# A change to a kernel

A Trainium2 kernel in raw Bass for eight cores. Each change is traced through the code before it is run; then its result is given, and at the end why.

## The inputs

The reference program's inputs, by name, type and shape, before any split over the cores:

~~~text
x: float32 [32, 512, 512]
cond_1024: float32 [32, 512]
mask_BxS_bk0: bool [32, 512]
L0_cond_ada_w: float32 [512, 1536]
L0_cond_ada_b: float32 [1536]
L0_cond_ssm_w1: float32 [512, 512]
L0_cond_ssm_b1: float32 [512]
L0_cond_ssm_w2: float32 [512, 512]
L0_cond_ssm_b2: float32 [512]
L0_cond_bwd_w1: float32 [512, 512]
L0_cond_bwd_b1: float32 [512]
L0_cond_bwd_w2: float32 [512, 512]
L0_cond_bwd_b2: float32 [512]
L0_cond_ffada_w: float32 [512, 1536]
L0_cond_ffada_b: float32 [1536]
L0_cond_ff_w1: float32 [512, 1024]
L0_cond_ff_b1: float32 [1024]
L0_cond_ff_w2: float32 [1024, 512]
L0_cond_ff_b2: float32 [512]
~~~

## The kernel

This version passes the check below. Parts that the changes do not touch are left out, as marked.

~~~python
from contextlib import ExitStack
import concourse.bass as bass
from concourse import mybir
F32 = mybir.dt.float32
BF16 = mybir.dt.bfloat16
F32R = mybir.dt.float32r
U32 = mybir.dt.uint32
I32 = mybir.dt.int32
ALU = mybir.AluOpType
ACT = mybir.ActivationFunctionType
AX = mybir.AxisListType
CORES = 8
P = 128
EPS = 1e-6
DMA = 16
CAP = 288
def build(nc, x, cond, mask, ada_w, ada_b, ssm_w1, ssm_b1, ssm_w2, ssm_b2, bwd_w1, bwd_b1, bwd_w2, bwd_b2,
          ffada_w, ffada_b, ff_w1, ff_b1, ff_w2, ff_b2, out):
    B, S, D = x.shape
    T = B * S
    C = T // P
    K = D // P
    J = 4
    W = J * P
    N = C // J
    LAST = N - 1
    PER = P // B
    HID = ff_w1.shape[1]
    M = HID // P
    HALF = M // 2
    G = 3
    SLOTS = G * P
    GROUP = [min(P, CAP - P * g) for g in range(G)]
# ... lines 34 to 39 stand in the diff
        def sb(name, shape, dt=F32):
            return ctx.enter_context(nc.sbuf_tensor(name, shape, dt))
        def sem(name):
            return ctx.enter_context(nc.semaphore(name))
        w1_hi, w1_lo = sb("w1_hi", [P, K, HID], F32R), sb("w1_lo", [P, K, HID], F32R)
        w2_hi, w2_lo = sb("w2_hi", [P, M, D], F32R), sb("w2_lo", [P, M, D], F32R)
        with nc.sbuf_tensor("early", [P, 2 * K * D + 2 * D + P], F32) as first:
# ... lines 47 to 50 left out
        xhat = sb("xhat", [P, J, D])
        x_sb = sb("x_sb", [P, 2 * J, D])
        raw = sb("raw", [P, 4, J, D])
        table_a, table_b = sb("table_a", [P, 4, D]), sb("table_b", [P, 4, D])
        scale_a, shift_a, gate_a, b2_a = [table_a[:, i, :] for i in range(4)]
        scale_b, shift_b, gate_b, gate_b2 = [table_b[:, i, :] for i in range(4)]
        with nc.sbuf_tensor("finding", [P, 4 * W], F32) as finding:
# ... lines 58 to 60 left out
        bias_rows = first[0:1, 2 * K * D:2 * K * D + 2 * D]
        biases = first[0:2 * M, 2 * K * D + 2 * D:2 * K * D + 2 * D + P]
# ... lines 63 to 65 left out
        finder = finding[0:J, 3 * SLOTS:3 * SLOTS + P]
# ... lines 67 to 69 left out
        upto, before, ones = halves[:, 0:P], halves[:, P:2 * P], halves[:, 2 * P:3 * P]
        cond_sb, silu_sb = whole[0:B, 0, :], whole[0:B, 1, :]
        siluT = sb("siluT", [P, K, P])
        ident = sb("ident", [P, P])[:, :]
        ones_row, one = sb("ones_row", [1, P]), sb("one", [P, 1])
        b1_all = sb("b1_all", [P, 2 * M])
        b1_b, b1_a = b1_all[:, 0:M], b1_all[:, M:2 * M]
        mask_u8 = sb("mask_u8", [P, C], mask.dtype)
        mask_bf, mask_f = sb("mask_bf", [P, C], BF16), sb("mask_f", [P, C])
        totals = sb("totals", [J, P], BF16)
        col_total, edges, col_no = sb("col_total", [J, 1]), sb("edges", [J, 2]), sb("col_no", [J, 1])
        tallies = sb("tallies", [P, 2], BF16)
        slot_of, place = sb("slot_of", [P, G]), sb("place", [P, G])
        tok_no = sb("tok_no", [P, G], U32)
        unmasked = sb("unmasked", [P, J])
        over_no = sb("over_no", [P, J], U32)
        last_count = sb("last_count", [1, 1])
        counts = sb("counts", [1, 1], I32)
        spare = sb("spare", [P, 1])
        stats, mean_var = sb("stats", [P, J, 6]), sb("mean_var", [P, J, 2])
        var_eps, minus_half, rstd = sb("var_eps", [P, J]), sb("minus_half", [P, J]), sb("rstd", [P, J])
        ps_o = [ctx.enter_context(nc.psum_tensor(f"ps_o{j}", [P, 512], F32)) for j in range(J)]
        ps_h = [ctx.enter_context(nc.psum_tensor(f"ps_h{i}", [P, 512], F32)) for i in range(2)]
        ps_x = [ctx.enter_context(nc.psum_tensor(f"ps_x{i}", [P, 512], F32)) for i in range(2)]
        norm_d = nc.dram_tensor("norm_rows", [P * J, D], F32).ap()
        ssm_d = nc.dram_tensor("ssm_rows", [CAP, D], F32).ap()
        mid_d = nc.dram_tensor("mid_rows", [T, D], F32).ap()
        x_cols = x.rearrange("b s d -> (b s) d").rearrange("(p c) d -> p c d", c=C)
        mid_cols = mid_d.rearrange("(p c) d -> p c d", c=C)
        out_cols = out.rearrange("b s d -> (b s) d").rearrange("(p c) d -> p c d", c=C)
        mask_in, cond_in, rows_in, b1_in, b2_in, ff_b2_in = (
            sem("mask_in"), sem("cond_in"), sem("rows_in"), sem("b1_in"), sem("b2_in"), sem("ff_b2_in"))
        x0_in = [sem(f"x0_in{i}") for i in range(2)]
        x_in = [sem(f"x_in{t}") for t in range(1, N)]
        early_in = [sem(f"early_in{i}") for i in range(4)]
        w1_in, w2_in = [sem(f"w1_in{i}") for i in range(3)], [sem(f"w2_in{i}") for i in range(2)]
        third_in, bias_in = [sem(f"third_in{i}") for i in range(4)], [sem(f"bias_in{i}") for i in range(4)]
        ssm_in = [sem(f"ssm_in{i}") for i in range(4)]
        xa_in, norm_stored = sem("xa_in"), sem("norm_stored")
        xc_in = [sem(f"xc_in{g}") for g in range(G)]
        rows_stored, over_in = sem("rows_stored"), [sem(f"over_in{j}") for j in range(J)]
        out_stored = [sem(f"out_stored{t}") for t in range(N)]
        consts_set, zeros_set, ident_ready, ones_ready = (
            sem("consts_set"), sem("zeros_set"), sem("ident_ready"), sem("ones_ready"))
        silu_done, cond_turned, siluT_ready, b1_turned, b1_ready = (
            sem("silu_done"), sem("cond_turned"), sem("siluT_ready"), sem("b1_turned"), sem("b1_ready"))
        first_done, table_b_set, mods_done, tables_ready, gate_b2_ready, b2_summed = (
            sem("first_done"), sem("table_b_set"), sem("mods_done"), sem("tables_ready"), sem("gate_b2_ready"),
            sem("b2_summed"))
        w1_hi_ready, w1_lo_ready, w2_hi_ready, w2_lo_ready = (
            sem("w1_hi_ready"), sem("w1_lo_ready"), sem("w2_hi_ready"), sem("w2_lo_ready"))
        ring_hi_ready, ring_lo_ready, ring_used = sem("ring_hi_ready"), sem("ring_lo_ready"), sem("ring_used")
        dve_step, waited = sem("dve_step"), sem("waited")
        mask_ready, totals_ps, totals_ready, ranks_ps, col_hot_ready, found_ps, tok_ready = (
            sem("mask_ready"), sem("totals_ps"), sem("totals_ready"), sem("ranks_ps"), sem("col_hot_ready"),
            sem("found_ps"), sem("tok_ready"))
        counts_ready, over_ready, over_zeroed, over_gated = (
# ... lines 127 to 133 stand in the diff
                self.mean_done = sem(f"{tag}_mean_done")
                self.var_ready = sem(f"{tag}_var_ready")
                self.rstd_ready = sem(f"{tag}_rstd_ready")
                self.scaled = sem(f"{tag}_scaled")
                self.xhat_ready = sem(f"{tag}_xhat_ready")
                self.x_turned = sem(f"{tag}_x_turned")
                self.y_hi_ready = sem(f"{tag}_y_hi_ready")
                self.y_lo_ready = sem(f"{tag}_y_lo_ready")
                self.h_summed = sem(f"{tag}_h_summed")
                self.h_hi_ready = sem(f"{tag}_h_hi_ready")
                self.h_lo_ready = sem(f"{tag}_h_lo_ready")
                self.o_summed = sem(f"{tag}_o_summed")
                self.biased = sem(f"{tag}_biased")
                self.gated = sem(f"{tag}_gated")
                self.out_ready = sem(f"{tag}_out_ready")
# ... lines 149 to 151 left out
        def wait_alone(eng, semaphore, value):
            eng.wait_ge(semaphore, value)
            eng.sem_inc(waited, 1)
        def x_tile(t):
            return x_sb[:, J * (t % 2):J * (t % 2) + J, :]
# ... lines 157 to 171 left out
        def ring_raw(i):
            part = [1, 2, 3, 0][i // HALF]
            if i < M:
                return raw[:, part, :, P * (i % HALF):P * (i % HALF) + P]
            return raw[:, part, i % HALF, :]
        xa, xc, over, ssm_rows = raw[:, 0, :, :], raw[:, 0, 0:G, :], raw[:, 1, :, :], raw[:, 2, 0:G, :]
# ... lines 178 to 185 stand in the diff
                             ).then_inc(early_in[i], DMA)
            def w1_columns(w):
                return w.rearrange("(k p) n -> p k n", p=P)
            def w2_rows(w):
                return w.rearrange("(m p) n -> p m n", p=P)
# ... lines 191 to 203 stand in the diff
                sp.dma_start(x_tile(t), x_cols[:, J * t:J * t + J, :]).then_inc(x_in[t - 1], DMA)
            load_x(1)
            sp.dma_start(b2_a, to_all(ssm_b2)).then_inc(b2_in, DMA)
            sp.dma_start(gate_b2, to_all(bwd_b2)).then_inc(b2_in, DMA)
            for i, (to, vec) in enumerate(((gate_b, ffada_b[2 * D:3 * D]), (scale_a, ada_b[D:2 * D]),
                                           (shift_a, ada_b[0:D]), (gate_a, ada_b[2 * D:3 * D]))):
                sp.dma_start(to, to_all(vec)).then_inc(bias_in[i], DMA)
            def load_third(i, w, c):
                sp.dma_start(raw[:, i, :, :], third(w, c)).then_inc(third_in[i], DMA)
            sp.wait_ge(w1_lo_ready, HALF)
# ... lines 214 to 216 left out
            sp.wait_ge(w2_lo_ready, HALF)
# ... lines 218 to 256 left out
            with sp.If(masked > CAP):
                sp.sem_inc(again, 1)
                for r, (first, second) in enumerate((((ssm_w1, bwd_w1), (ssm_w2, bwd_w2)),
# ... lines 260 to 267 left out
                    for t in range(N):
# ... lines 269 to 271 left out
                        of = mid_cols if r else x_cols
                        sp.dma_start(x_tile(0), of[:, J * t:J * t + J, :]).then_inc(again_in, DMA)
                        sp.wait_ge(g_.out_ready, J * s + J)
                        to = out_cols if r else mid_cols
                        sp.dma_start(to[:, J * t:J * t + J, :], x_tile(0)).then_inc(again_stored, DMA)
                sp.wait_ge(again_stored, DMA * 2 * N)
        @block.gpsimd
        def _(pool):
# ... lines 280 to 284 left out
            pool.wait_ge(zeros_set, 1)
            nc.gpsimd.affine_select(out=ident, in_=ident, compare_op=ALU.not_equal, fill=1.0, base=0,
                                    pattern=[[-1, P]], channel_multiplier=1).then_inc(ident_ready, 1)
            count_up(diff, [[1, P]], 0, -1)
# ... lines 289 to 294 stand in the diff
                    nc.gpsimd.tensor_tensor(out=rstd[:, first:end], in0=var_eps[:, first:end],
                                            in1=minus_half[:, first:end], op=ALU.pow).then_inc(pipe.rstd_ready, 1)
            power(b, 0)
            for m in range(M):
# ... lines 299 to 306 left out
            nc.gpsimd.tensor_tensor(b2_a, b2_a, gate_b2, ALU.add).then_inc(b2_summed, 1)
# ... lines 308 to 317 left out
            for i in range(2 * M):
                pool.wait_ge(ring_hi_ready, i + 1)
                if i < M:
                    to, cut = ring_w1(ring_lo, i), ring_w1(ring_hi, i)
                else:
                    to, cut = ring_lo[:, i % RING, :], ring_hi[:, i % RING, :]
                nc.gpsimd.tensor_tensor(to, ring_raw(i), cut.bitcast(F32), ALU.subtract).then_inc(ring_lo_ready, 1)
                if i == M:
                    nc.gpsimd.memset(over, 0.0).then_inc(over_zeroed, 1)
            wait_alone(pool, over_zeroed, 1)
            wait_alone(pool, over_ready, 1)
            wait_alone(pool, rows_stored, G * DMA)
            for j in range(J):
                nc.gpsimd.indirect_dma_start(
                    out=over[:, j, :], out_offset=None, in_=ssm_d[0:CAP, :],
                    in_offset=bass.IndirectOffsetOnAxis(ap=over_no[:, j:j + 1], axis=0),
                    bounds_check=CAP - 1, oob_is_err=False).then_inc(over_in[j], DMA)
            power(b, 3)
            masked = outside(pool)
            with pool.If(masked > CAP):
                for s in range(2 * N):
                    power(g_, s)
# ... lines 340 to 347 stand in the diff
            def cut(to, of):
                return nc.scalar.activation(to, of, ACT.Copy)
            def cut_w1(m):
                cut(w1_cut(w1_hi, m), raw_w1(m)).then_inc(w1_hi_ready, 1)
            def cut_w2(m):
                act.wait_ge(w2_in[m // HALF], DMA)
                cut(w2_hi[:, m, :], raw_w2(m)).then_inc(w2_hi_ready, 1)
            def cut_input(pipe, t, banks=(0, 1, 0, 1), of=ps_x, width=W):
                for k in range(K):
                    act.wait_ge(pipe.x_turned, K * t + k + 1)
                    cut(y_hi[:, k, 0:width], of[banks[k]][:, 0:width]).then_inc(pipe.y_hi_ready, 1)
            def cut_hidden(pipe, s, b1, func, width=W, between=lambda m: None):
                for m in range(M):
                    act.wait_ge(pipe.h_summed, M * s + m + 1)
                    if m >= 2:
                        act.wait_ge(pipe.h_lo_ready, M * s + m - 1)
                    summed = ps_h[m % 2][:, 0:width]
                    nc.scalar.activation(whole[:, m % 2, 0:width], summed, func, bias=b1[:, m:m + 1])
                    nc.scalar.activation(h_hi[:, m, 0:width], summed, func, bias=b1[:, m:m + 1]
# ... lines 367 to 378 stand in the diff
                for i in (2 * m, 2 * m + 1):
                    if i < HALF:
                        act.wait_ge(w1_in[2], DMA)
                        cut_w1(HALF + i)
                    elif i < HALF + M:
                        cut_w2(i - HALF)
            cut_hidden(b, 0, b1_b, ACT.Gelu_apprx_tanh, W, cut_weights)
            cut_input(b, 1)
            cut_hidden(b, 1, b1_b, ACT.Gelu_apprx_tanh)
            load_table(ACT.Gelu)
            def cut_ring(i):
# ... lines 390 to 397 stand in the diff
                cut_ring(i)
            cut_input(a, 0, (0, 1, 0, 1), ps_x, CAP)
            cut_hidden(a, 0, b1_a, ACT.Gelu, CAP, lambda m: cut_ring(m + RING))
            load_table(ACT.Gelu_apprx_tanh)
            cut_ring(M + RING)
            cut_ring(M + RING + 1)
            cut_ring(M + RING + 2)
            for k in range(K):
                act.wait_ge(b.x_turned, K * 2 + k + 1)
                cut(y_hi[:, k, :], ps_x[k % 2][:, :]).then_inc(b.y_hi_ready, 1)
# ... lines 408 to 429 left out
        def _(dve):
            steps = [0]
            def link(ins):
                steps[0] += 1
                ins.then_inc(dve_step, 1)
                dve.wait_ge(dve_step, steps[0])
# ... lines 436 to 438 left out
            def measure(pipe, t, tokens, arrived=None):
                def variance(first, end):
                    dve.wait_ge(pipe.mean_done, J * t + end)
                    nc.vector.tensor_scalar(var_eps[:, first:end], mean_var[:, first:end, 1], EPS, None, ALU.add
                                            ).then_inc(pipe.var_ready, 1)
                for j in range(J + 1):
                    if j < J:
                        if arrived:
                            dve.wait_ge(arrived[j], DMA)
                        nc.vector.bn_stats(stats[:, j, :], tokens[:, j, :]).then_inc(pipe.stats_done, 1)
                    if j:
                        dve.wait_ge(pipe.stats_done, J * t + j)
                        nc.vector.bn_aggr(mean_var[:, j - 1, :], stats[:, j - 1, :]).then_inc(pipe.mean_done, 1)
                    if j == J - 1:
                        variance(0, j)
                    if j == J:
                        variance(j - 1, j)
            def scale(pipe, t, tokens, to, by):
                dve.wait_ge(pipe.mean_done, J * t + J)
                for j in range(J):
                    nc.vector.scalar_tensor_tensor(out=to[:, j, :], in0=tokens[:, j, :], scalar=mean_var[:, j, 0:1],
                                                   in1=by, op0=ALU.subtract, op1=ALU.mult).then_inc(pipe.scaled, 1)
            def normal(pipe, t, to, plus):
                for j in range(J):
                    dve.wait_ge(pipe.rstd_ready, 2 * t + 1 + (j == J - 1))
                    dve.wait_ge(pipe.scaled, J * t + j + 1)
                    nc.vector.scalar_tensor_tensor(out=to[:, j, :], in0=to[:, j, :], scalar=rstd[:, j:j + 1],
                                                   in1=plus, op0=ALU.mult, op1=ALU.add).then_inc(pipe.xhat_ready, 1)
            def low_input(pipe, t, banks=(0, 1, 0, 1), of=ps_x, width=W):
                for k in range(K):
                    dve.wait_ge(pipe.y_hi_ready, K * t + k + 1)
                    nc.vector.tensor_tensor(y_lo[:, k, 0:width], of[banks[k]][:, 0:width],
                                            y_hi[:, k, 0:width].bitcast(F32), ALU.subtract
                                            ).then_inc(pipe.y_lo_ready, 1)
            def low_hidden(pipe, s, between=lambda m: None, width=W):
                for m in range(M):
                    dve.wait_ge(pipe.h_hi_ready, M * s + m + 1)
                    nc.vector.tensor_tensor(h_lo[:, m, 0:width], whole[:, m % 2, 0:width],
# ... lines 477 to 506 stand in the diff
                nc.vector.tensor_copy(mask_bf[:, :], mask_u8[:, :]).then_inc(mask_ready, 1)
                link(nc.vector.tensor_copy(mask_f[:, :], mask_u8[:, :]))
                nc.vector.tensor_scalar(unmasked[:, :], mask_f[:, C - J:C], -NOT_MASKED, NOT_MASKED, ALU.mult, ALU.add)
                nc.vector.tensor_scalar(upto, diff, 0.0, None, ALU.is_ge).then_inc(mask_ready, 1)
                nc.vector.tensor_scalar(before, diff, 0.0, None, ALU.is_gt).then_inc(mask_ready, 1)
                with nc.allow_low_precision("counts up to 16 are exact"):
                    nc.vector.tensor_reduce(tallies[:, 0:1], mask_f[:, 0:C - J], AX.X, ALU.add)
# ... lines 514 to 536 stand in the diff
                found = ps_x[0][:, 0:SLOTS].rearrange("p (g i) -> p g i", g=G)
                slots = slot_of[:, :].rearrange("p (g o) -> p g o", o=1)
                link(nc.vector.tensor_tensor(upto_slot, found[:, :, 0:P - 1], slots.to_broadcast([P, G, P - 1]),
                                             ALU.is_le))
                link(nc.vector.tensor_reduce(place[:, :], upto_slot, AX.X, ALU.add))
# ... lines 542 to 556 stand in the diff
                nc.vector.scalar_tensor_tensor(out=to, in0=summed, scalar=plus, in1=to, op0=ALU.add, op1=ALU.add
                                               ).then_inc(tables_ready, 1)
            def based(t):
                nc.vector.tensor_tensor(x_tile(t), x_tile(t), table_b[:, 3:4, :].to_broadcast([P, J, D]), ALU.add
                                        ).then_inc(b.biased, 1)
            def gate_sub(t, j, summed, part=slice(0, D)):
                nc.vector.tensor_tensor(summed, summed, gate_b[:, part], ALU.mult).then_inc(b.gated, 1)
            def add_sub(t, j, summed, part=slice(0, D), more=0):
                dve.wait_ge(b.gated, J * t + j + 1 + more)
                to = x_tile(t)[:, j, part]
                nc.vector.tensor_tensor(to, summed, to, ALU.add).then_inc(b.out_ready, 1)
            def gate_tile(t):
                dve.wait_ge(b.biased, t + 1)
                dve.wait_ge(b.o_summed, t + 1)
                for j in range(J):
                    gate_sub(t, j, ps_o[j][:, :])
# ... lines 573 to 591 stand in the diff
            scale(a, 0, xa, xa, scale_a)
            low_input(b, 1)
            normal(a, 0, xa, shift_a)
            gate_tile(0)
            low_hidden(b, 1)
            based(1)
            dve.wait_ge(x_in[1], DMA)
            measure(b, 2, x_tile(2))
            scale(b, 2, x_tile(2), xhat, scale_b)
            low_input(a, 0, (0, 1, 0, 1), ps_x, CAP)
            normal(b, 2, xhat, shift_b)
# ... lines 603 to 611 stand in the diff
            dve.wait_ge(b2_summed, 1)
            for g in range(G):
# ... lines 614 to 632 stand in the diff
            normal(b, 3, xhat, shift_b)
            based(2)
            low_input(b, 3)
            gate_tile(2)
# ... lines 637 to 648 left out
            with dve.If(masked > CAP):
                dve.wait_ge(again, 1)
                for r in range(2):
# ... lines 652 to 659 left out
                    for t in range(N):
# ... lines 661 to 669 left out
                        for j in range(J):
# ... lines 671 to 679 left out
                            else:
# ... lines 681 to 686 left out
                                nc.vector.scalar_tensor_tensor(
                                    out=tokens[:, j, :], in0=ps_o[j][:, :], scalar=mask_f[:, J * t + j:J * t + j + 1],
                                    in1=tokens[:, j, :], op0=ALU.mult, op1=ALU.add).then_inc(g_.out_ready, 1)
                dve.wait_ge(again_in, DMA)
        @block.tensor
        def _(pe):
            def idle_matmuls(n):
                for _ in range(n):
                    nc.tensor.matmul(ps_h[0][:, 0:P], ident, ident, start=True, stop=True)
            pe.wait_ge(ident_ready, 1)
            idle_matmuls(4)
            pe.wait_ge(silu_done, 1)
# ... lines 699 to 709 stand in the diff
                        pe.wait_ge(early_in[2 * i + k // 2], DMA)
                    last = nc.tensor.matmul(ps_x[i][:, :], siluT[:, k, :], early[:, i, k, :], start=False,
# ... lines 712 to 717 stand in the diff
                for k in range(K):
                    last = nc.tensor.transpose(ps_o[k][:, P * j:P * j + P], xhat[:, j, P * k:P * k + P], ident)
                    if j == J - 1:
                        last.then_inc(b.x_turned, 1)
            def modulation(i, to):
                pe.wait_ge(third_in[i], DMA)
                for k in range(K):
                    last = nc.tensor.matmul(to[:, :], siluT[:, k, :], raw[:, i, k, :], start=(k == 0),
                                            stop=(k == K - 1))
                last.then_inc(mods_done, 1)
            def turn_chunk(pipe, t, k):
                if k == 0:
                    pe.wait_ge(pipe.xhat_ready, J * t + J)
                if k >= 2:
                    pe.wait_ge(pipe.y_lo_ready, K * t + k - 1)
                for j in range(J):
                    last = nc.tensor.transpose(ps_x[k % 2][:, P * j:P * j + P], xhat[:, j, P * k:P * k + P], ident)
                last.then_inc(pipe.x_turned, 1)
# ... lines 736 to 745 left out
            def layer1(pipe, s, between=lambda m: None):
                for m in range(M):
                    if m >= 2:
                        pe.wait_ge(pipe.h_hi_ready, M * s + m - 1)
                    if pipe is b and s == 0:
                        pe.wait_ge(w1_lo_ready, m + 1)
                    for k in range(K):
                        if m == 0:
                            pe.wait_ge(pipe.y_lo_ready, K * s + k + 1)
                        cut_hi, cut_lo = w1_hi[:, k, P * m:P * m + P], w1_lo[:, k, P * m:P * m + P]
                        to, hi, lo = ps_h[m % 2][:, :], y_hi[:, k, :], y_lo[:, k, :]
                        nc.tensor.matmul(to, cut_hi, hi, start=(k == 0), stop=False)
                        nc.tensor.matmul(to, cut_hi, lo, start=False, stop=False)
                        last = nc.tensor.matmul(to, cut_lo, hi, start=False, stop=(k == K - 1))
                    last.then_inc(pipe.h_summed, 1)
                    between(m)
            def add_products(j, m, to, part=slice(0, D)):
                hi, lo = h_hi[:, m, P * j:P * j + P], h_lo[:, m, P * j:P * j + P]
# ... lines 764 to 770 stand in the diff
                    pe.wait_ge(pipe.h_lo_ready, M * s + m + 1)
                    for j in range(J):
# ... lines 773 to 811 stand in the diff
            for m in range(M):
                if m >= 2:
                    pe.wait_ge(a.h_hi_ready, m - 1)
                pe.wait_ge(ring_lo_ready, m + 1)
                cut_hi, cut_lo = ring_w1(ring_hi, m), ring_w1(ring_lo, m)
                for k in range(K):
                    if m == 0:
                        pe.wait_ge(a.y_lo_ready, k + 1)
                    to, hi, lo = ps_h[m % 2][:, 0:CAP], y_hi[:, k, 0:CAP], y_lo[:, k, 0:CAP]
                    nc.tensor.matmul(to, cut_hi[:, k, :], hi, start=(k == 0), stop=False)
# ... lines 822 to 830 stand in the diff
                cut_hi, cut_lo = ring_hi[:, (M + m) % RING, :], ring_lo[:, (M + m) % RING, :]
                for g in range(G):
                    n = GROUP[g]
                    hi, lo, to = h_hi[:, m, P * g:P * g + n], h_lo[:, m, P * g:P * g + n], ps_o[g][0:n, :]
                    nc.tensor.matmul(to, hi, cut_hi, start=(m == 0), stop=False)
                    nc.tensor.matmul(to, hi, cut_lo, start=False, stop=False)
                    last = nc.tensor.matmul(to, lo, cut_hi, start=False, stop=(m == M - 1))
                last.then_inc(a.o_summed if m == M - 1 else ring_used, 1)
                if m in TURN_AFTER:
# ... lines 840 to 846 stand in the diff
                for m in range(M):
                    if j == 0:
                        pe.wait_ge(b.h_lo_ready, M * LAST + m + 1)
                    last = add_products(j, m, ps_o[j][:, :])
# ... lines 851 to 870 left out
def kernel(**inputs):
# ... lines 872 to 874 left out
    x, mask = np.asarray(inputs['x']), np.asarray(inputs['mask_BxS_bk0'])
    rows, length, features = x.shape
# ... lines 877 to 891 left out
    for core in range(CORES):
# ... lines 893 to 895 left out
~~~

## The check

Each version is built for the chip and then run in the instruction-level simulator with its race detector on. The run must end, and the outputs must be finite and agree with the reference within bounds. A version can fail by a data race, a semaphore race, a deadlock, NaN or inf, wrong values, a read of memory that it has not written, or a refusal by the build. The simulator fills memory that was never written with NaN and refuses most reads of bytes that still belong to an earlier tile. The race detector takes semaphore waits and drains, with what follows from them, as order. Queue order serves between TensorE's matmuls and transposes, except in the row-tile case below; on another engine it does not order a compute instruction's write after an earlier compute instruction's read, whatever the distance. It also counts as data races, when nothing orders them, two engines on one PSUM bank and 32-partition quadrant, reads included; two matmuls from different row tiles of one tiling mode into one bank and quadrant; and two Pool instructions in which different Q7 cores both read or both write the same 16 partitions, the cores being counted from each operand's start partition. A wait on an engine's compute instruction covers its earlier compute instructions. Most reads of SBUF or PSUM bytes last written under another tensor's name are refused, padding included.

## Change 1, to the kernel above

~~~diff
--- before.py
+++ after.py
@@ -34,6 +34,8 @@
     RING = 3
     NOT_MASKED = float(4 * T)
     TURN_AFTER = [2, 3, 4, 5]
+    LATE_TURN_AFTER = [3, 4, 5, 6]
+    GATE_AFTER, ADD_AFTER = [0, 2, 4, 5], [1, 3, 4, 6]
     assert HID == 2 * D and K == HALF == J and C == N * J and P % B == 0 and SLOTS - P < CAP <= SLOTS <= W
     ctx = ExitStack()
     with ctx:
@@ -127,7 +129,7 @@
             sem("counts_ready"), sem("over_ready"), sem("over_zeroed"), sem("over_gated"))
         again, again_raw, again_hi, again_lo, again_in, again_stored = (
             sem("again"), sem("again_raw"), sem("again_hi"), sem("again_lo"), sem("again_in"), sem("again_stored"))
-        centred, x3_fixed = sem("centred"), sem("x3_fixed")
+        plus_one, x3_fixed = sem("plus_one"), sem("x3_fixed")
         class Pipe:
             def __init__(self, tag):
                 self.stats_done = sem(f"{tag}_stats_done")
@@ -178,8 +180,6 @@
         @block.sync
         def _(sp):
             sp.dma_start(bias_rows[0:1, :], ffada_b[0:2 * D].rearrange("(o d) -> o d", o=1)).then_inc(rows_in, DMA)
-            for i in range(2):
-                sp.dma_start(x_sb[:, 2 * i:2 * i + 2, :], x_cols[:, 2 * i:2 * i + 2, :]).then_inc(x0_in[i], DMA)
             for i in range(4):
                 c, k = (1, 0)[i // 2], K // 2 * (i % 2)
                 sp.dma_start(early[:, i // 2, k:k + K // 2, :], third(ffada_w, c)[:, k:k + K // 2, :]
@@ -191,13 +191,7 @@
             for i in range(2):
                 sp.dma_start(raw[:, 0, :, 2 * P * i:2 * P * i + 2 * P],
                              w1_columns(ff_w1[:, 2 * P * i:2 * P * i + 2 * P])).then_inc(w1_in[i], DMA)
-            with nc.allow_non_contiguous_dma(reason="rows of 512 bytes"):
-                sp.dma_start(biases[0:M, :], ff_b1.rearrange("(m p) -> m p", p=P)).then_inc(b1_in, DMA)
-                sp.dma_start(biases[M:M + HALF, :], ssm_b1.rearrange("(m p) -> m p", p=P)).then_inc(b1_in, DMA)
-                sp.dma_start(biases[M + HALF:2 * M, :], bwd_b1.rearrange("(m p) -> m p", p=P)).then_inc(b1_in, DMA)
             sp.dma_start(raw[:, 1, :, :], w1_columns(ff_w1[:, D:HID])).then_inc(w1_in[2], DMA)
-            sp.dma_start(mask_u8[:, :], mask.rearrange("b s -> (b s)").rearrange("(p c) -> p c", c=C)
-                         ).then_inc(mask_in, DMA)
             sp.dma_start(raw[:, 2, :, :], w2_rows(ff_w2[0:D, :])).then_inc(w2_in[0], DMA)
             sp.dma_start(raw[:, 3, :, :], w2_rows(ff_w2[D:HID, :])).then_inc(w2_in[1], DMA)
             def load_x(t):
@@ -289,6 +283,9 @@
             count_up(slot_no, [[1, SLOTS]], 0, 0)
             count_up(col_no[:, :], [[0, 1]], 0, 1)
             count_up(slot_of[:, :], [[P, G]], 0, 1)
+            pool.wait_ge(rows_in, DMA)
+            nc.gpsimd.tensor_scalar(bias_rows[0:1, D:2 * D], bias_rows[0:1, D:2 * D], 1.0, None, ALU.add
+                                    ).then_inc(plus_one, 1)
             def power(pipe, t):
                 for i, (first, end) in enumerate(((0, J - 1), (J - 1, J))):
                     pool.wait_ge(pipe.var_ready, 2 * t + i + 1)
@@ -340,8 +337,16 @@
         @block.scalar
         def _(act):
             act.dma_start(cond_sb, cond).then_inc(cond_in, DMA)
+            act.dma_start(mask_u8[:, :], mask.rearrange("b s -> (b s)").rearrange("(p c) -> p c", c=C)
+                          ).then_inc(mask_in, DMA)
+            for i in range(2):
+                act.dma_start(x_sb[:, 2 * i:2 * i + 2, :], x_cols[:, 2 * i:2 * i + 2, :]).then_inc(x0_in[i], DMA)
             act.wait_ge(cond_in, DMA)
             nc.scalar.activation(silu_sb, cond_sb, ACT.Silu).then_inc(silu_done, 1)
+            with nc.allow_non_contiguous_dma(reason="rows of 512 bytes"):
+                act.dma_start(biases[0:M, :], ff_b1.rearrange("(m p) -> m p", p=P)).then_inc(b1_in, DMA)
+                act.dma_start(biases[M:M + HALF, :], ssm_b1.rearrange("(m p) -> m p", p=P)).then_inc(b1_in, DMA)
+                act.dma_start(biases[M + HALF:2 * M, :], bwd_b1.rearrange("(m p) -> m p", p=P)).then_inc(b1_in, DMA)
             def load_table(func):
                 act.wait_ge(consts_set, 1)
                 nc.scalar.activation(spare[:, :], minus_half[:, 0:1], func)
@@ -367,12 +372,16 @@
                                          ).then_inc(pipe.h_hi_ready, 1)
                     between(m)
             load_table(ACT.Gelu_apprx_tanh)
-            for m in range(HALF):
-                act.wait_ge(w1_in[m // 2], DMA)
-                cut_w1(m)
+            act.wait_ge(w1_in[0], DMA)
+            cut_w1(0)
+            cut_w1(1)
             cut_input(b, 0, range(K), ps_o)
+            act.wait_ge(w1_in[1], DMA)
+            cut_w1(2)
+            cut_w1(3)
+            act.wait_ge(b.scaled, J)
+            cut(scale_b, ps_x[0][:, :]).then_inc(table_b_set, 1)
             act.wait_ge(b.xhat_ready, J)
-            nc.scalar.activation(scale_b, ps_x[0][:, :], ACT.Identity, bias=one[:, 0:1]).then_inc(table_b_set, 1)
             cut(shift_b, ps_x[1][:, :]).then_inc(table_b_set, 1)
             act.wait_ge(b1_ready, 1)
             def cut_weights(m):
@@ -390,8 +399,10 @@
                 act.wait_ge(ssm_in[i // HALF], DMA)
                 if i < RING:
                     act.wait_ge(tok_ready, 1)
+                elif i - RING < M:
+                    act.wait_ge(a.h_summed, i - RING + 1)
                 else:
-                    act.wait_ge(ring_used, i - RING + 1)
+                    act.wait_ge(ring_used, i - RING - M + 1)
                 to = ring_w1(ring_hi, i) if i < M else ring_hi[:, i % RING, :]
                 cut(to, ring_raw(i)).then_inc(ring_hi_ready, 1)
             for i in range(RING):
@@ -477,30 +488,6 @@
                                             h_hi[:, m, 0:width].bitcast(F32), ALU.subtract
                                             ).then_inc(pipe.h_lo_ready, 1)
                     between(m)
-            dve.wait_ge(cond_turned, 1)
-            nc.vector.tensor_copy(
-                siluT[:, :, :].rearrange("p k (b q) -> p (k b) q", q=PER),
-                ps_h[0][:, 0:K * B].rearrange("p (n o) -> p n o", o=1).to_broadcast([P, K * B, PER])
-            ).then_inc(siluT_ready, 1)
-            measure(b, 0, x_tile(0), [x0_in[j // 2] for j in range(J)])
-            for j in range(J):
-                dve.wait_ge(b.mean_done, j + 1)
-                dve.wait_ge(b.rstd_ready, 1 + (j == J - 1))
-                nc.vector.tensor_scalar(xhat[:, j, :], x_tile(0)[:, j, :], mean_var[:, j, 0:1], rstd[:, j:j + 1],
-                                        ALU.subtract, ALU.mult).then_inc(centred, 1)
-            dve.wait_ge(first_done, 1)
-            for j in range(J):
-                dve.wait_ge(centred, j + 1)
-                nc.vector.scalar_tensor_tensor(out=xhat[:, j, :], in0=ps_x[0][:, :], scalar=1.0, in1=xhat[:, j, :],
-                                               op0=ALU.add, op1=ALU.mult).then_inc(b.scaled, 1)
-            dve.wait_ge(first_done, 2)
-            for j in range(J):
-                dve.wait_ge(b.scaled, j + 1)
-                nc.vector.tensor_tensor(xhat[:, j, :], ps_x[1][:, :], xhat[:, j, :], ALU.add
-                                        ).then_inc(b.xhat_ready, 1)
-            dve.wait_ge(b1_turned, 1)
-            nc.vector.tensor_copy(b1_all[:, :], ps_h[1][:, 0:2 * M]).then_inc(b1_ready, 1)
-            low_input(b, 0, range(K), ps_o)
             def find_1():
                 dve.wait_ge(mask_in, DMA)
                 dve.wait_ge(consts_set, 5)
@@ -514,23 +501,23 @@
                     nc.vector.tensor_reduce(tallies[:, 1:2], mask_f[:, C - J:C], AX.X, ALU.add).then_inc(mask_ready, 1)
             def find_2():
                 dve.wait_ge(totals_ps, 1)
-                nc.vector.tensor_copy(totals[:, :], ps_x[0][0:J, 0:P]).then_inc(totals_ready, 1)
-                link(nc.vector.tensor_copy(col_total[:, :], ps_x[0][0:J, 0:1]))
-                nc.vector.tensor_copy(last_count[:, :], ps_x[1][0:1, P + 1:P + 2])
-                link(nc.vector.tensor_copy(spare[0:1, :], ps_x[1][0:1, P:P + 1]))
+                nc.vector.tensor_copy(totals[:, :], ps_h[1][0:J, 0:P]).then_inc(totals_ready, 1)
+                link(nc.vector.tensor_copy(col_total[:, :], ps_h[1][0:J, 0:1]))
+                nc.vector.tensor_copy(last_count[:, :], ps_h[1][0:1, P + 1:P + 2])
+                link(nc.vector.tensor_copy(spare[0:1, :], ps_h[1][0:1, P:P + 1]))
                 nc.vector.scalar_tensor_tensor(out=counts[0:1, 0:1], in0=spare[0:1, :], scalar=float(T),
                                                in1=last_count[:, :], op0=ALU.mult, op1=ALU.add
                                                ).then_inc(counts_ready, 1)
             def find_3():
                 dve.wait_ge(ranks_ps, 1)
-                nc.vector.tensor_copy(finder[:, 0:P - 1], ps_x[0][0:J, P:2 * P - 1])
-                link(nc.vector.tensor_copy(edges[:, 1:2], ps_x[0][0:J, 2 * P - 1:2 * P]))
+                nc.vector.tensor_copy(finder[:, 0:P - 1], ps_h[1][0:J, 2 * P:3 * P - 1])
+                link(nc.vector.tensor_copy(edges[:, 1:2], ps_h[1][0:J, 3 * P - 1:3 * P]))
                 nc.vector.tensor_copy(finder[:, P - 1:P], col_no[:, :])
                 nc.vector.tensor_tensor(edges[:, 0:1], edges[:, 1:2], col_total[:, :], ALU.subtract)
                 link(nc.vector.tensor_scalar(in_col, slot_no, edges[:, 1:2], None, ALU.is_lt))
                 nc.vector.scalar_tensor_tensor(out=col_hot, in0=slot_no, scalar=edges[:, 0:1], in1=in_col,
                                                op0=ALU.is_ge, op1=ALU.mult).then_inc(col_hot_ready, 1)
-                nc.vector.tensor_tensor(over_no[:, :], ps_x[1][:, 0:J], unmasked[:, :], ALU.add
+                nc.vector.tensor_tensor(over_no[:, :], ps_h[1][:, 3 * P:3 * P + J], unmasked[:, :], ALU.add
                                         ).then_inc(over_ready, 1)
             def find_4():
                 dve.wait_ge(found_ps, 1)
@@ -542,15 +529,33 @@
                 nc.vector.scalar_tensor_tensor(out=tok_no[:, :], in0=place[:, :], scalar=float(J),
                                                in1=found[:, :, P - 1], op0=ALU.mult, op1=ALU.add
                                                ).then_inc(tok_ready, 1)
+            find_1()
+            dve.wait_ge(cond_turned, 1)
+            nc.vector.tensor_copy(
+                siluT[:, :, :].rearrange("p k (b q) -> p (k b) q", q=PER),
+                ps_h[0][:, 0:K * B].rearrange("p (n o) -> p n o", o=1).to_broadcast([P, K * B, PER])
+            ).then_inc(siluT_ready, 1)
+            find_2()
+            find_3()
+            measure(b, 0, x_tile(0), [x0_in[j // 2] for j in range(J)])
+            dve.wait_ge(first_done, 1)
+            scale(b, 0, x_tile(0), xhat, ps_x[0][:, :])
+            dve.wait_ge(first_done, 2)
+            normal(b, 0, xhat, ps_x[1][:, :])
+            dve.wait_ge(b1_turned, 1)
+            nc.vector.tensor_copy(b1_all[:, :], ps_h[1][:, 0:2 * M]).then_inc(b1_ready, 1)
+            low_input(b, 0, range(K), ps_o)
             def between_0(m):
-                if m == 0:
-                    find_1()
-                if m == 2:
-                    find_2()
+                if m == 1:
+                    find_4()
                 if m == 4:
-                    find_3()
+                    dve.wait_ge(x_in[0], DMA)
+                    measure(b, 1, x_tile(1))
+                if m == 5:
+                    dve.wait_ge(table_b_set, 2)
+                    scale(b, 1, x_tile(1), xhat, scale_b)
                 if m == 6:
-                    find_4()
+                    normal(b, 1, xhat, shift_b)
             def add_bias(i, to, summed, plus=0.0):
                 dve.wait_ge(bias_in[i], DMA)
                 dve.wait_ge(mods_done, i + 1)
@@ -573,19 +578,15 @@
                 for j in range(J):
                     add_sub(t, j, ps_o[j][:, :])
             low_hidden(b, 0, between_0)
-            dve.wait_ge(x_in[0], DMA)
-            measure(b, 1, x_tile(1))
-            add_bias(0, gate_b, ps_x[0][:, :])
-            scale(b, 1, x_tile(1), xhat, scale_b)
-            add_bias(1, scale_a, ps_x[1][:, :], 1.0)
-            normal(b, 1, xhat, shift_b)
-            add_bias(2, shift_a, ps_h[0][:, :])
+            add_bias(0, gate_b, ps_o[0][:, :])
+            add_bias(1, scale_a, ps_o[1][:, :], 1.0)
             dve.wait_ge(ff_b2_in, DMA)
             dve.wait_ge(tables_ready, 1)
             nc.vector.tensor_tensor(gate_b2, gate_b2, gate_b, ALU.mult).then_inc(gate_b2_ready, 1)
-            add_bias(3, gate_a, ps_h[1][:, :])
+            add_bias(2, shift_a, ps_x[0][:, :])
             dve.wait_ge(gate_b2_ready, 1)
             based(0)
+            add_bias(3, gate_a, ps_x[1][:, :])
             dve.wait_ge(xa_in, DMA)
             measure(a, 0, xa)
             dve.wait_ge(tables_ready, 3)
@@ -603,9 +604,10 @@
             dve.wait_ge(b.biased, 2)
             dve.wait_ge(b.o_summed, 2)
             def between_a(m):
-                if m < J:
-                    gate_sub(1, m, ps_o[m][:, :])
-                    add_sub(1, m, ps_o[m][:, :])
+                if m in GATE_AFTER:
+                    gate_sub(1, GATE_AFTER.index(m), ps_o[GATE_AFTER.index(m)][:, :])
+                if m in ADD_AFTER:
+                    add_sub(1, ADD_AFTER.index(m), ps_o[ADD_AFTER.index(m)][:, :])
             low_hidden(a, 0, between_a, CAP)
             low_input(b, 2)
             dve.wait_ge(a.o_summed, 1)
@@ -614,19 +616,28 @@
                 n = GROUP[g]
                 nc.vector.tensor_tensor(ssm_rows[0:n, g, :], ps_o[g][0:n, :], b2_a[0:n, :], ALU.add
                                         ).then_inc(a.out_ready, 1)
-            def add_ssm():
-                for j in range(J):
-                    dve.wait_ge(over_in[j], DMA)
-                nc.vector.tensor_tensor(over, over, table_a[:, 2:3, :].to_broadcast([P, J, D]), ALU.mult
-                                        ).then_inc(over_gated, 1)
-                dve.wait_ge(x_in[2], DMA)
-                dve.wait_ge(over_gated, 1)
-                nc.vector.tensor_tensor(x_tile(3), x_tile(3), over, ALU.add).then_inc(x3_fixed, 1)
-                dve.wait_ge(x3_fixed, 1)
+            def gate_over(j):
+                dve.wait_ge(over_in[j], DMA)
+                nc.vector.tensor_tensor(over[:, j, :], over[:, j, :], gate_a, ALU.mult).then_inc(over_gated, 1)
+            def add_over(j):
+                dve.wait_ge(over_gated, j + 1)
+                to = x_tile(3)[:, j, :]
+                nc.vector.tensor_tensor(to, to, over[:, j, :], ALU.add).then_inc(x3_fixed, 1)
             def between_2(m):
+                if m == 4:
+                    dve.wait_ge(x_in[2], DMA)
+                    gate_over(0)
+                    gate_over(1)
                 if m == 5:
-                    add_ssm()
+                    add_over(0)
+                    add_over(1)
+                    gate_over(2)
                 if m == 6:
+                    gate_over(3)
+                    add_over(2)
+                    add_over(3)
+                if m == 7:
+                    dve.wait_ge(x3_fixed, J)
                     measure(b, 3, x_tile(3))
             low_hidden(b, 2, between_2)
             scale(b, 3, x_tile(3), xhat, scale_b)
@@ -699,11 +710,22 @@
             for k in range(K):
                 last = nc.tensor.transpose(ps_h[0][:, B * k:B * k + B], silu_sb[:, P * k:P * k + P], ident[0:B, 0:B])
             last.then_inc(cond_turned, 1)
+            column = mask_bf[:, C - J:C]
+            pe.wait_ge(mask_ready, 4)
+            nc.tensor.matmul(ps_h[1][:, P:P + 2], ones, tallies[:, :], start=True, stop=True)
+            nc.tensor.matmul(ps_h[1][0:J, 0:P], column, ones, start=True, stop=True).then_inc(totals_ps, 1)
             pe.wait_ge(ones_ready, 1)
-            pe.wait_ge(rows_in, DMA)
+            pe.wait_ge(plus_one, 1)
             for i, part in enumerate((slice(D, 2 * D), slice(0, D))):
                 nc.tensor.matmul(ps_x[i][:, :], ones_row[0:1, :], bias_rows[0:1, part], start=True, stop=False)
             pe.wait_ge(siluT_ready, 1)
+            pe.wait_ge(counts_ready, 1)
+            nc.tensor.matmul(ps_h[1][0:J, 2 * P:3 * P], column, upto, start=True, stop=False)
+            nc.tensor.matmul(ps_h[1][0:J, 2 * P:3 * P], before[0:J, 0:J], totals[:, :], start=False, stop=True)
+            nc.tensor.matmul(ps_h[1][:, 3 * P:3 * P + J], before, column, start=True, stop=False)
+            nc.tensor.matmul(ps_h[1][:, 3 * P:3 * P + J], totals[:, :], before[0:J, 0:J], start=False, stop=True
+                             ).then_inc(ranks_ps, 1)
+            idle_matmuls(4)
             for i in range(2):
                 for k in range(K):
                     if k % 2 == 0:
@@ -712,6 +734,7 @@
                                             stop=(k == K - 1))
                 last.then_inc(first_done, 1)
             pe.wait_ge(b1_in, 3 * DMA)
+            pe.wait_ge(over_ready, 1)
             nc.tensor.transpose(ps_h[1][:, 0:2 * M], biases, ident[0:2 * M, 0:2 * M]).then_inc(b1_turned, 1)
             for j in range(J):
                 pe.wait_ge(b.xhat_ready, j + 1)
@@ -764,7 +787,7 @@
                 nc.tensor.matmul(to, hi, w2_hi[:, m, part], start=(m == 0), stop=False)
                 nc.tensor.matmul(to, hi, w2_lo[:, m, part], start=False, stop=False)
                 return nc.tensor.matmul(to, lo, w2_hi[:, m, part], start=False, stop=(m == M - 1))
-            def layer2(pipe, s, turn):
+            def layer2(pipe, s, turn, turn_after=TURN_AFTER):
                 for m in range(M):
                     if pipe is b and s == 0:
                         pe.wait_ge(w2_lo_ready, m + 1)
@@ -773,39 +796,28 @@
                         last = add_products(j, m, ps_o[j][:, :])
                     if m == M - 1:
                         last.then_inc(pipe.o_summed, 1)
-                    if m in TURN_AFTER:
-                        turn(TURN_AFTER.index(m))
+                    if m in turn_after:
+                        turn(turn_after.index(m))
             def find_slots(m):
-                column = mask_bf[:, C - J:C]
                 if m == 1:
-                    pe.wait_ge(mask_ready, 4)
                     pe.wait_ge(table_b_set, 2)
-                    nc.tensor.matmul(ps_x[1][:, P:P + 2], ones, tallies[:, :], start=True, stop=True)
-                    nc.tensor.matmul(ps_x[0][0:J, 0:P], column, ones, start=True, stop=True).then_inc(totals_ps, 1)
-                if m == 3:
-                    pe.wait_ge(counts_ready, 1)
-                    nc.tensor.matmul(ps_x[0][0:J, P:2 * P], column, upto, start=True, stop=False)
-                    nc.tensor.matmul(ps_x[0][0:J, P:2 * P], before[0:J, 0:J], totals[:, :], start=False, stop=True)
-                    nc.tensor.matmul(ps_x[1][:, 0:J], before, column, start=True, stop=False)
-                    nc.tensor.matmul(ps_x[1][:, 0:J], totals[:, :], before[0:J, 0:J], start=False, stop=True
-                                     ).then_inc(ranks_ps, 1)
-                if m == 5:
                     pe.wait_ge(col_hot_ready, 1)
                     for g in range(G):
                         last = nc.tensor.matmul(ps_x[0][:, P * g:P * g + P], col_hot[:, P * g:P * g + P], finder,
                                                 start=True, stop=True)
                     last.then_inc(found_ps, 1)
             layer1(b, 0, find_slots)
-            pe.wait_ge(over_ready, 1)
+            modulation(0, ps_o[0])
+            modulation(1, ps_o[1])
             pe.wait_ge(tok_ready, 1)
-            modulation(0, ps_x[0])
-            modulation(1, ps_x[1])
-            pe.wait_ge(b.h_hi_ready, M)
-            modulation(2, ps_h[0])
-            modulation(3, ps_h[1])
+            modulation(2, ps_x[0])
+            modulation(3, ps_x[1])
             pe.wait_ge(tables_ready, 2)
-            layer2(b, 0, lambda k: turn_chunk(b, 1, k))
-            pe.wait_ge(tables_ready, 4)
+            def turn_after_tables(k):
+                if k == 0:
+                    pe.wait_ge(tables_ready, 4)
+                turn_chunk(b, 1, k)
+            layer2(b, 0, turn_after_tables)
             layer1(b, 1)
             pe.wait_ge(b.out_ready, J)
             layer2(b, 1, turn_slots)
@@ -822,9 +834,7 @@
                     nc.tensor.matmul(to, cut_hi[:, k, :], lo, start=False, stop=False)
                     last = nc.tensor.matmul(to, cut_lo[:, k, :], hi, start=False, stop=(k == K - 1))
                 last.then_inc(a.h_summed, 1)
-                wait_alone(pe, a.h_summed, m + 1)
-                pe.sem_inc(ring_used, 1)
-            pe.wait_ge(b.out_ready, 2 * J)
+            pe.wait_ge(b.out_ready, J + G)
             for m in range(M):
                 pe.wait_ge(ring_lo_ready, M + m + 1)
                 pe.wait_ge(a.h_lo_ready, m + 1)
@@ -840,7 +850,7 @@
                     turn_chunk(b, 2, TURN_AFTER.index(m))
             layer1(b, 2)
             pe.wait_ge(a.out_ready, G)
-            layer2(b, 2, lambda k: turn_chunk(b, 3, k))
+            layer2(b, 2, lambda k: turn_chunk(b, 3, k), LATE_TURN_AFTER)
             layer1(b, 3)
             pe.wait_ge(b.out_ready, J * LAST)
             for j in range(J - 1):
~~~

### Trace

1. The diff, in order:
- Constants `LATE_TURN_AFTER`, `GATE_AFTER`, `ADD_AFTER`; semaphore `centred` becomes `plus_one`.
- SP loses the x0, b1 and mask loads; ACT issues them (`mask_in`, `x0_in`, `b1_in`).
- Pool adds 1.0 to `bias_rows[0:1, D:2*D]`, after `rows_in`.
- ACT: w1 cuts split around `cut_input`; `scale_b` is copied from ps_x[0] after `b.scaled`; `cut_ring` waits on `a.h_summed`, then `ring_used`.
- DVE: `find_1` to `find_3` move before tile 0's measurement and use ps_h[1]; tile 0 uses `scale`/`normal`; `find_4` goes to m=1; tile 1's input work goes to m=4, 5, 6.
- DVE: the bias sums read ps_o[0], ps_o[1], ps_x[0], ps_x[1]; gating, overflow addition and tile 3 measurement are spread out.
- PE: counting matmuls go to ps_h[1]; modulation banks, turn positions and the ring wait change.

2. Modulation arithmetic. Pool waits `rows_in` >= 16, adds one to columns 512 to 1023 on partition 0, and increments `plus_one`. PE waits `plus_one` and uses `slice(D, 2 * D)` for i=0, so ps_x[0] is 1+scale and ps_x[1] is shift. `scale` forms (x-mean)*(1+scale); `normal` multiplies by rstd and adds shift. Each has one PSUM tensor input, which VectorE allows. ACT reads ps_x[0] only after `b.scaled` >= 4 and ps_x[1] after `b.xhat_ready` >= 4, so DVE has left each bank. This closes.

3. ps_h[1]. PE writes columns 128 to 129 and then 0 to 127 on partitions 0 to 3, and signals `totals_ps`. DVE reads them in `find_2`, whose last instruction increments `counts_ready`. PE waits for it before columns 256 to 387. Do the start flags destroy a partial sum? Each group is closed before the next starts, and the Trainium skill's PSUM page says `first_mm` clears bits, not data. DVE's last read increments `over_ready`; PE waits for that before transposing `biases` into the bank. No bank conflict here. `idle_matmuls(4)` uses ps_h[0] only after `siluT_ready`.

4. Operands of the first counting matmuls. `mask_ready` reaches 4 through the `mask_bf` copy, `upto`, `before` and the second tally. The write of `ones` is in a left-out part, so its location cannot be quoted; no fault is claimed from it.

5. What does `find_2` share with other engines now that it runs before layer 1? Its lines include `link(nc.vector.tensor_copy(spare[0:1, :], ps_h[1][0:1, P:P + 1]))`, followed by a read `in0=spare[0:1, :]`. ACT's `load_table` also writes this tensor: `nc.scalar.activation(spare[:, :], minus_half[:, 0:1], func)`, over all 128 partitions, partition 0 included. `spare` is `[P, 1]`, so both writes cover partition 0's four bytes.

6. Is there an order from ACT to DVE? ACT's program is: cond, mask and x0 DMAs, wait `cond_in`, Silu with `silu_done`, three b1 DMAs, then `load_table(ACT.Gelu_apprx_tanh)`. DVE reaches `find_2` through `mask_in` and `consts_set` 5 (in `find_1`), `cond_turned`, and `totals_ps`. PE's path to `totals_ps` takes `ident_ready`, `silu_done`, and `mask_ready` 4. The only ACT compute completion in this chain is `silu_done`, attached to the instruction before the table load. The mask DMA was also issued before it. None covers the later write to `spare`, which has no increment of its own. The first later ACT increment is `w1_hi_ready` from `cut_w1(0)`, and nothing before `find_2` waits for that on a printed path.

7. Is there an order from DVE to ACT instead? `load_table` waits only `consts_set` >= 1. `find_1` requires `consts_set` >= 5, and no DVE increment after `find_2` is waited for before the table activation. `cond_in` is a DMA count, and `counts_ready` is not waited for there. The two writes, and ACT's write against DVE's later read, are therefore unordered both ways.

8. Was this ordered earlier? Formerly `find_2` ran in `between_0(2)`, after `dve.wait_ge(pipe.h_hi_ready, M * s + m + 1)` with value 3. That increment comes from a hidden activation after the initial `load_table` on ACT, and a wait on a compute instruction covers earlier compute instructions of that engine. Moving `find_2` above `measure(b, 0, ...)` removes exactly that edge. If ACT's write landed between the copy and the count calculation, `counts` would also be wrong, but the race exists whatever the timing.

9. `find_4`. PE at m=1 waits `table_b_set` 2 and `col_hot_ready` before writing ps_x[0]; ACT has read both ps_x banks by then. DVE first takes `b.h_hi_ready` 2, then `found_ps` 1. PE does not need DVE's m=1 result to reach it, so no cycle. ACT cuts the ring only after `tok_ready`.

10. Modulation banks. `modulation(0, ps_o[0])` follows layer 1, whose `y_lo_ready` waits to 4 cover DVE's reads of ps_o in `low_input`. PE then waits `tok_ready` before ps_x[0]. DVE's sums into `gate_b` and `scale_a` give `tables_ready` 2 before layer 2 overwrites ps_o. `turn_chunk(b, 1, 0)` runs after `tables_ready` 4, so ps_x is free. DVE's route to 4 takes `mods_done` 1 to 4 and the loads, none depending on layer 2. This closes.

11. Ring. For i=3 ACT waits `a.h_summed` 1, for i=10 it waits 8, for i=11 `ring_used` 1, and for i=15 `ring_used` 5. In the second ring loop, m=0 to 6 give `ring_used` 1 to 7. These match three slots with M=8.

12. Gating of tile 1. Gates for banks 0, 1, 2, 3 fall at m=0, 2, 4, 5 and additions at 1, 3, 4, 6. PE waits `b.out_ready` 4+3=7 before writing ps_o[0..2] for the slots; bank 3 is untouched by that layer. Layer 2 of tile 2 then waits `a.out_ready` 3, which DVE issues after the bank 3 addition. This closes.

13. Overflow rows. Gates 0 and 1 at m=4, additions 0 and 1 with gate 2 at m=5, gate 3 and additions 2 and 3 at m=6; each addition waits `over_gated` j+1. Measurement waits `x3_fixed` 4. The turns of tile 3 start at m=3 of layer 2 and wait for `xhat_ready` 16; DVE's work up to there does not need that layer. No cycle appears.

14. The fault met first is the pair on `spare`: ACT's initial table activation against DVE's `find_2` copy and read. It arises at the start of every run and no printed wait orders it under any schedule. The remaining changes close, apart from the unprinted write of `ones`. The forecast is a data race reported by the detector.

Verdict before the run: it fails with a data race (chance of passing: 4 in 100).

### Result

The version failed with a data race.

~~~text
RaceCondition: Single-core race (core 0)
WRITE(spare) without proper synchronization with prior op WRITE(spare) which is Activation instruction #9, but this WRITE is only synchronized with Activation instructions through #5.
Prior Instruction I-367 : ACT Activation wait:S[consts_set]>=1 out=[dt.float32@spare_set:[[1, 128], [1, 1]]] in=[dt.float32@minus_half_set:[[4, 128], [1, 1]], 0, 1, 0] func=ActivationFunctionType.Gelu_apprx_tanh 
Current Instruction I-1021 : DVE TensorCopy out=[dt.float32@spare_set:[[1, 1], [1, 1]]] in=[dt.float32@ps_h1_set+128:[[512, 1], [1, 1]]]  update:S[dve_step]++1
~~~

## Trying a fix

Steps 5 to 8 found this: I-1021 is the `spare` copy in `find_2`, I-367 the first `load_table` activation, #9, while DVE is synchronized only through #5. The count needs bytes ACT never writes; widening `last_count` keeps the early `find_2` and adds no wait.

~~~diff
--- before.py
+++ after.py
@@ -86,5 +86,5 @@
         unmasked = sb("unmasked", [P, J])
         over_no = sb("over_no", [P, J], U32)
-        last_count = sb("last_count", [1, 1])
+        last_count = sb("last_count", [1, 2])
         counts = sb("counts", [1, 1], I32)
         spare = sb("spare", [P, 1])
@@ -504,8 +504,7 @@
                 nc.vector.tensor_copy(totals[:, :], ps_h[1][0:J, 0:P]).then_inc(totals_ready, 1)
                 link(nc.vector.tensor_copy(col_total[:, :], ps_h[1][0:J, 0:1]))
-                nc.vector.tensor_copy(last_count[:, :], ps_h[1][0:1, P + 1:P + 2])
-                link(nc.vector.tensor_copy(spare[0:1, :], ps_h[1][0:1, P:P + 1]))
-                nc.vector.scalar_tensor_tensor(out=counts[0:1, 0:1], in0=spare[0:1, :], scalar=float(T),
-                                               in1=last_count[:, :], op0=ALU.mult, op1=ALU.add
+                link(nc.vector.tensor_copy(last_count[:, :], ps_h[1][0:1, P:P + 2]))
+                nc.vector.scalar_tensor_tensor(out=counts[0:1, 0:1], in0=last_count[:, 0:1], scalar=float(T),
+                                               in1=last_count[:, 1:2], op0=ALU.mult, op1=ALU.add
                                                ).then_inc(counts_ready, 1)
             def find_3():
~~~

One linked copy brings both tallies into `last_count`, column 0 the first and column 1 the last, so the product and sum are unchanged. `spare` is then written by ACT alone in the printed lines. The tensor grows by four bytes, a small risk to the space total. A second fault may have been hidden, most plausibly around the unprinted write of `ones` or the moved loads, but the printed waits of the other steps hold. Chance of passing: 77 in 100.

The patched version passed the check.

The run confirms that giving the count its own bytes removes the race and that nothing else fails the check; it was not run on a chip. The patch cures the fault: the printed lines leave `spare` to ACT alone, no wait is added, and the early `find_2` stays. No other printed place needs the same mend.

## Why change 1 failed

The deciding rule is the check's: a wait on an engine's compute instruction covers that engine's earlier compute instructions, not later ones. `silu_done` therefore says nothing of the table activation that follows Silu.

Before the change, `find_2` came after `b.h_hi_ready` had reached 3, an increment from ACT instructions later than that activation.

A chip could be harmed: the Trainium skill's overview page calls unsynchronised access to the same memory a real hazard. An ACT write between DVE's copy and its read would corrupt `counts` (not run).

The trace in hindsight. The forecast of a data race was right, and steps 5 to 8 decided it. Step 8's "exactly that edge" is too narrow: `find_2` also lost the `b.y_hi_ready` waits of `low_input(b, 0, ...)` and, through PE's path to `totals_ps`, the wait on `table_b_set` 2, each of which also covered the table activation. Recounted: ring waits 1, 8, 1 and 5 for i=3, 10, 11 and 15; `b.out_ready` 4+3=7; `xhat_ready` 12+4=16. Step 4 left open the write of `ones`, which is in a left-out line. The patched version leaves that access alone and passes, so the check has no objection to it, nor to the moves closed in steps 2, 3 and 9 to 13. The trace named no second fault.

To carry over. When a block moves earlier in one engine's program, list every scratch tensor it shares with another engine, throwaway outputs such as a table-load target included, and, where either engine writes the shared bytes, check that waits, direct or through other engines, still order the two accesses one way or the other.
